# Startup schedule of the first batch pair unrolled by hand on TensorE, VectorE and ScalarE, weight and late-table loads spread between the row fetches, and the last pair's row transposes reordered

A Trainium2 kernel in raw Bass, reviewed for correctness before it was run.

## The reference

~~~python
import numpy as np
import jax
import jax.numpy as jnp
def _softmax(x, axis=-1):
    return jax.nn.softmax(x, axis=axis)
def _gelu(x):
    return jax.nn.gelu(x, approximate=True)
def _silu(x):
    return jax.nn.silu(x)
def _sigmoid(x):
    return jax.nn.sigmoid(x)
def _layernorm(x, axis=-1, eps=1e-05):
    m = jnp.mean(x, axis=axis, keepdims=True)
    v = jnp.var(x, axis=axis, keepdims=True)
    return (x - m) / jnp.sqrt(v + eps)
def _scatter_add(tgt, idx, src, axis=0):
    return tgt.at[idx].add(src)
def _segment_sum(src, seg, n):
    return jax.ops.segment_sum(src, seg, n)
kernel_name = 'mk_dlrm_tower_d1_rec_r8_011a5e'
def setup_inputs(seed: int=0):
    np.random.seed(seed)
    _w = jnp.asarray
    def _rec_inputs():
        import jax
        import jax.numpy as jnp
        _tk = jax.random.key(seed)
        ids = jnp.stack([jax.random.randint(jax.random.fold_in(_tk, 200 + f), (2048,), 0, v, jnp.int32) for f, v in enumerate([1000, 1250, 12500, 1250, 125000, 1250, 12500, 1000, 1000, 1250, 1000, 12500, 1250, 12500, 1000, 1250, 12500, 1000, 1000, 1000, 12500, 1250, 1000, 1000, 1250, 1000])], axis=1)
        tbl_0 = 0.05 * jax.random.normal(jax.random.fold_in(_tk, 500 + 0), (1000, 128), jnp.float32)
        tbl_1 = 0.05 * jax.random.normal(jax.random.fold_in(_tk, 500 + 1), (1250, 128), jnp.float32)
        tbl_2 = 0.05 * jax.random.normal(jax.random.fold_in(_tk, 500 + 2), (12500, 128), jnp.float32)
        tbl_3 = 0.05 * jax.random.normal(jax.random.fold_in(_tk, 500 + 3), (1250, 128), jnp.float32)
        tbl_4 = 0.05 * jax.random.normal(jax.random.fold_in(_tk, 500 + 4), (125000, 128), jnp.float32)
        tbl_5 = 0.05 * jax.random.normal(jax.random.fold_in(_tk, 500 + 5), (1250, 128), jnp.float32)
        tbl_6 = 0.05 * jax.random.normal(jax.random.fold_in(_tk, 500 + 6), (12500, 128), jnp.float32)
        tbl_7 = 0.05 * jax.random.normal(jax.random.fold_in(_tk, 500 + 7), (1000, 128), jnp.float32)
        tbl_8 = 0.05 * jax.random.normal(jax.random.fold_in(_tk, 500 + 8), (1000, 128), jnp.float32)
        tbl_9 = 0.05 * jax.random.normal(jax.random.fold_in(_tk, 500 + 9), (1250, 128), jnp.float32)
        tbl_10 = 0.05 * jax.random.normal(jax.random.fold_in(_tk, 500 + 10), (1000, 128), jnp.float32)
        tbl_11 = 0.05 * jax.random.normal(jax.random.fold_in(_tk, 500 + 11), (12500, 128), jnp.float32)
        tbl_12 = 0.05 * jax.random.normal(jax.random.fold_in(_tk, 500 + 12), (1250, 128), jnp.float32)
        tbl_13 = 0.05 * jax.random.normal(jax.random.fold_in(_tk, 500 + 13), (12500, 128), jnp.float32)
        tbl_14 = 0.05 * jax.random.normal(jax.random.fold_in(_tk, 500 + 14), (1000, 128), jnp.float32)
        tbl_15 = 0.05 * jax.random.normal(jax.random.fold_in(_tk, 500 + 15), (1250, 128), jnp.float32)
        tbl_16 = 0.05 * jax.random.normal(jax.random.fold_in(_tk, 500 + 16), (12500, 128), jnp.float32)
        tbl_17 = 0.05 * jax.random.normal(jax.random.fold_in(_tk, 500 + 17), (1000, 128), jnp.float32)
        tbl_18 = 0.05 * jax.random.normal(jax.random.fold_in(_tk, 500 + 18), (1000, 128), jnp.float32)
        tbl_19 = 0.05 * jax.random.normal(jax.random.fold_in(_tk, 500 + 19), (1000, 128), jnp.float32)
        tbl_20 = 0.05 * jax.random.normal(jax.random.fold_in(_tk, 500 + 20), (12500, 128), jnp.float32)
        tbl_21 = 0.05 * jax.random.normal(jax.random.fold_in(_tk, 500 + 21), (1250, 128), jnp.float32)
        tbl_22 = 0.05 * jax.random.normal(jax.random.fold_in(_tk, 500 + 22), (1000, 128), jnp.float32)
        tbl_23 = 0.05 * jax.random.normal(jax.random.fold_in(_tk, 500 + 23), (1000, 128), jnp.float32)
        tbl_24 = 0.05 * jax.random.normal(jax.random.fold_in(_tk, 500 + 24), (1250, 128), jnp.float32)
        tbl_25 = 0.05 * jax.random.normal(jax.random.fold_in(_tk, 500 + 25), (1000, 128), jnp.float32)
        _rk = jax.random.fold_in(_tk, 7)
        r_dense_output = -0.000520686 + 1.00062 * jax.random.normal(jax.random.fold_in(_rk, 101), (2048, 128), jnp.float32)
        W_top1 = 0.0405887 * jax.random.normal(jax.random.fold_in(_tk, 801), (607, 512), jnp.float32)
        W_top2 = 0.0441942 * jax.random.normal(jax.random.fold_in(_tk, 802), (512, 256), jnp.float32)
        W_top3 = 0.0625 * jax.random.normal(jax.random.fold_in(_tk, 803), (256, 1), jnp.float32)
        b_top1 = jnp.zeros((512,), jnp.float32)
        b_top2 = jnp.zeros((256,), jnp.float32)
        return (r_dense_output, ids, tbl_0, tbl_1, tbl_2, tbl_3, tbl_4, tbl_5, tbl_6, tbl_7, tbl_8, tbl_9, tbl_10, tbl_11, tbl_12, tbl_13, tbl_14, tbl_15, tbl_16, tbl_17, tbl_18, tbl_19, tbl_20, tbl_21, tbl_22, tbl_23, tbl_24, tbl_25, W_top1, b_top1, W_top2, b_top2, W_top3)
    r_dense_output, ids, tbl_0, tbl_1, tbl_2, tbl_3, tbl_4, tbl_5, tbl_6, tbl_7, tbl_8, tbl_9, tbl_10, tbl_11, tbl_12, tbl_13, tbl_14, tbl_15, tbl_16, tbl_17, tbl_18, tbl_19, tbl_20, tbl_21, tbl_22, tbl_23, tbl_24, tbl_25, W_top1, b_top1, W_top2, b_top2, W_top3 = _rec_inputs()
    def _L0_rec_setup():
        import jax, jax.numpy as jnp
        import numpy as np
        B, NUM_SPARSE, D = (2048, 26, 128)
        key = jax.random.key(seed)
        k1, k2 = jax.random.split(key)
        dense_output = jax.random.normal(k1, (B, D), dtype=jnp.float32)
        embeddings = jax.random.normal(k2, (B, NUM_SPARSE, D), dtype=jnp.float32)
        return {'dense_output': dense_output, 'embeddings': embeddings}
    _L0_rec_all = _L0_rec_setup()
    _L0_rec_in = {k: v for k, v in _L0_rec_all.items() if k in ()}
    del _L0_rec_all
    return {'r_dense_output': r_dense_output, 'ids': ids, 'tbl_0': tbl_0, 'tbl_1': tbl_1, 'tbl_2': tbl_2, 'tbl_3': tbl_3, 'tbl_4': tbl_4, 'tbl_5': tbl_5, 'tbl_6': tbl_6, 'tbl_7': tbl_7, 'tbl_8': tbl_8, 'tbl_9': tbl_9, 'tbl_10': tbl_10, 'tbl_11': tbl_11, 'tbl_12': tbl_12, 'tbl_13': tbl_13, 'tbl_14': tbl_14, 'tbl_15': tbl_15, 'tbl_16': tbl_16, 'tbl_17': tbl_17, 'tbl_18': tbl_18, 'tbl_19': tbl_19, 'tbl_20': tbl_20, 'tbl_21': tbl_21, 'tbl_22': tbl_22, 'tbl_23': tbl_23, 'tbl_24': tbl_24, 'tbl_25': tbl_25, 'W_top1': W_top1, 'b_top1': b_top1, 'W_top2': W_top2, 'b_top2': b_top2, 'W_top3': W_top3}
def reference(r_dense_output, ids, tbl_0, tbl_1, tbl_2, tbl_3, tbl_4, tbl_5, tbl_6, tbl_7, tbl_8, tbl_9, tbl_10, tbl_11, tbl_12, tbl_13, tbl_14, tbl_15, tbl_16, tbl_17, tbl_18, tbl_19, tbl_20, tbl_21, tbl_22, tbl_23, tbl_24, tbl_25, W_top1, b_top1, W_top2, b_top2, W_top3):
    import jax
    import jax.numpy as jnp
    def _L0_rec_ref(dense_output, embeddings):
        import jax, jax.numpy as jnp
        import numpy as np
        B, NUM_SPARSE, D = (2048, 26, 128)
        combined = jnp.concatenate([dense_output[:, None, :], embeddings], axis=1)
        interactions = jnp.einsum('bfd,bgd->bfg', combined, combined)
        F = combined.shape[1]
        iu, ju = jnp.triu_indices(F, k=1)
        interactions_flat = interactions[:, iu, ju]
        return jnp.concatenate([dense_output, interactions_flat], axis=1)
    e = jnp.stack([tbl_0[ids[:, 0]], tbl_1[ids[:, 1]], tbl_2[ids[:, 2]], tbl_3[ids[:, 3]], tbl_4[ids[:, 4]], tbl_5[ids[:, 5]], tbl_6[ids[:, 6]], tbl_7[ids[:, 7]], tbl_8[ids[:, 8]], tbl_9[ids[:, 9]], tbl_10[ids[:, 10]], tbl_11[ids[:, 11]], tbl_12[ids[:, 12]], tbl_13[ids[:, 13]], tbl_14[ids[:, 14]], tbl_15[ids[:, 15]], tbl_16[ids[:, 16]], tbl_17[ids[:, 17]], tbl_18[ids[:, 18]], tbl_19[ids[:, 19]], tbl_20[ids[:, 20]], tbl_21[ids[:, 21]], tbl_22[ids[:, 22]], tbl_23[ids[:, 23]], tbl_24[ids[:, 24]], tbl_25[ids[:, 25]]], axis=1)
    z = _L0_rec_ref(r_dense_output, e)
    z = z.reshape(z.shape[0], -1)
    h = jnp.concatenate([z, r_dense_output], axis=1)
    h = jnp.maximum(h @ W_top1 + b_top1, 0.0)
    h = jnp.maximum(h @ W_top2 + b_top2, 0.0)
    y = h @ W_top3
    return y
_drawn_inputs = setup_inputs
def setup_inputs(seed=0):
    import zlib
    import numpy as np
    out = dict(_drawn_inputs(seed))
    spreads = {'b_top1': (0.0, 0.1), 'b_top2': (0.0, 0.1)}
    factors = {}
    for name, (base, spread) in spreads.items():
        noise = np.random.default_rng([zlib.crc32(name.encode()), seed]).standard_normal(out[name].shape)
        drawn = base * np.exp(spread * noise) if base else spread * noise
        out[name] = jnp.asarray(drawn.astype(out[name].dtype))
    for name, factor in factors.items():
        out[name] = (out[name] * factor).astype(out[name].dtype)
    return out
~~~

## The kernel before

This version passed the check below.

~~~python
from contextlib import ExitStack
import concourse.bass as bass
from concourse import mybir
F32 = mybir.dt.float32
F32R = mybir.dt.float32r
U32 = mybir.dt.uint32
F16 = mybir.dt.float16
I32 = mybir.dt.int32
ALU = mybir.AluOpType
ACT = mybir.ActivationFunctionType
P = 128
D = 128
TABLE_ROWS = [1000, 1250, 12500, 1250, 125000, 1250, 12500, 1000, 1000, 1250, 1000, 12500, 1250,
              12500, 1000, 1250, 12500, 1000, 1000, 1000, 12500, 1250, 1000, 1000, 1250, 1000]
SELECTED = [0, 7, 8, 10, 14, 17, 18]
FETCHED = [f for f in range(len(TABLE_ROWS)) if f not in SELECTED]
SLOTS = [0] + [1 + f for f in SELECTED] + [1 + f for f in FETCHED]
LATE = SELECTED[5:]
F = len(SLOTS)
K_MAX = (F - 1) // 2
PAIRS = F * (F - 1) // 2
ZC = 3
ZK = PAIRS // ZC
SUB = 32
QUADS = P // SUB
GM = P - SUB + F
ROWS = 1000
CHUNKS = 8
CR = ROWS // CHUNKS
PARTS = 2
LEADING = 0xFFFFF000
STAGES = 4
RING = 3
NS = len(SELECTED)
NL = len(LATE)
NE = NS - NL
NF = len(FETCHED)
S0 = 1 + NS
GROUP_SIZES = [4, 4, 4, 4, 2, 1]
GROUPS = [(S0 + sum(GROUP_SIZES[:g]), S0 + sum(GROUP_SIZES[:g + 1])) for g in range(len(GROUP_SIZES))]
NG = len(GROUPS)
assert GROUPS[-1][1] == F
GRAMS = 4
GB = SUB // GRAMS
TURNS = NG + 1
SKIPPED = 2
BANKS = 2
def group_turn(i, u, g):
    if isinstance(i, int) and i == 0:
        return SKIPPED + u * NG + g
    return i * (2 * TURNS) + (u * TURNS + (g + 1 if g else 0))
def pairs_turn(i, u, last=False):
    return i * (2 * TURNS) + (2 * TURNS + u if last else (u + 2) * TURNS + 1)
def turn_bank(u, g, first):
    return group_turn(0, u, g) % BANKS if first else (u * TURNS + (g + 1 if g else 0)) % BANKS
def pairs_bank(u, last):
    return pairs_turn(0, u, last) % BANKS
def pair_rows():
    first = {}
    n = D
    for a in range(F):
        for b in range(a + 1, F):
            first[a, b] = n
            n += 1
    rows = []
    for k in range(1, K_MAX + 1):
        for f in range(F):
            a, b = SLOTS[f], SLOTS[(f + k) % F]
            rows.append(first[min(a, b), max(a, b)])
    return rows
def tower(nc, dense_t, ids_fetched, ids_selected, tables, w1_pairs, w1_dense, w2, w3, b1, b2, out):
    B = dense_t.shape[1]
    H1 = w1_dense.shape[2]
    H2 = w2.shape[1]
    C1 = H1 // P
    N = 2 * P
    NP = B // N
    ROW = CHUNKS * D
    assert (C1, GRAMS, NG, NS, NL) == (4, 4, 6, 7, 2)
    with ExitStack() as ctx:
        def sb(name, shape, dt):
            return ctx.enter_context(nc.sbuf_tensor(name, shape, dt))
        def psum(name, shape):
            return ctx.enter_context(nc.psum_tensor(name, shape, F32))
        def sem(name):
            return ctx.enter_context(nc.semaphore(name))
        ident = sb("ident", [P, P], F32)
        row_i = sb("row_i", [CR, 1], I32)
        row_id = sb("row_id", [CR, 1], F32)
        w1z = sb("w1z", [ZK, ZC, H1], F32)
        w1ab = sb("w1ab", [P, 2, H1], F32)
        w1d = sb("w1d", [P, H1], F32)
        w2s = sb("w2s", [P, C1, H2], F32)
        b1s = sb("b1s", [P, C1], F32)
        w3s = sb("w3s", [P, H2], F32)
        b2s = sb("b2s", [P, H2], F32)
        parts = sb("parts", [CR, NS, PARTS, ROW], F32R)
        idx = sb("idx", [P, 2, NF + NL], I32)
        late_rows = sb("late_rows", [P, 2, NL, D], F32)
        rows = sb("rows", [P, 2, NF, D], F32)
        ids_b = sb("ids_b", [CR, NS, N], I32)
        ids_s = sb("ids_s", [CR, NS, N], F16)
        onehot = sb("onehot", [CR, RING, CHUNKS, N], F32R)
        staged = sb("staged", [P, S0, N], F32)
        feat = sb("feat", [P, 2, P, SUB], F32)
        gram = sb("gram", [P, 2, F, SUB], F32)
        z = sb("z", [P, 2, F + K_MAX, SUB], F32)
        pairs = sb("pairs", [P, 2, K_MAX, F], F32)
        zt = sb("zt", [P, ZC + 1, N], F32)
        h1 = sb("h1", [P, C1, N], F32)
        h2 = sb("h2", [P, 2, H2], F32)
        h2w = sb("h2w", [P, 2, H2], F32)
        y = sb("y", [P, B // P], F32)
        yt = sb("yt", [B // P, P], F32)
        staging = feat[0:CR, 1, :, :].rearrange("p s f -> p (s f)")
        tables_s = [staging[:, k * ROW:(k + 1) * ROW] for k in range(STAGES)]
        leading = [z[0:CR, :, :, :].rearrange("p u g f -> p (u g f)")[:, k * ROW:(k + 1) * ROW]
                   for k in range(2)]
        late_table = h1[0:CR, :, :].rearrange("p c n -> p (c n)")
        late_leading = sb("late_leading", [CR, ROW], F32)[:, :]
        turn_ps = psum("turn_ps", [P, 2, 512])
        gram_ps = psum("gram_ps", [P, 2, GB * P])
        pick_ps = psum("pick_ps", [P, 512])[:, 0:N]
        mlp_ps = psum("mlp_ps", [P, 512])[:, 0:N]
        ids_in = [sem(f"ids_in{u}") for u in range(2)]
        rows_in = [[sem(f"rows_in{u}_{g}") for g in range(NG)] for u in range(2)]
        late_in = [sem(f"late_in{u}") for u in range(2)]
        ids_b_in = sem("ids_b_in")
        staged_in = sem("staged_in")
        zt_in = sem("zt_in")
        table_in = [sem(f"table_in{o}") for o in range(NS)]
        w1z_in = sem("w1z_in")
        w1ab_in = sem("w1ab_in")
        mlp_in = sem("mlp_in")
        y_out = sem("y_out")
        pool_passed = sem("pool_passed")
        sp_passed = sem("sp_passed")
        ident_zero = sem("ident_zero")
        ident_done = sem("ident_done")
        row_i_done = sem("row_i_done")
        row_id_done = sem("row_id_done")
        feat_zero = sem("feat_zero")
        w1d_done = sem("w1d_done")
        leading_done = sem("leading_done")
        high_done = sem("high_done")
        low_done = sem("low_done")
        late_turned = sem("late_turned")
        late_taken = sem("late_taken")
        turned = sem("turned")
        turn_taken = sem("turn_taken")
        staged_taken = sem("staged_taken")
        ids_s_done = sem("ids_s_done")
        onehot_done = sem("onehot_done")
        picked = sem("picked")
        pick_taken = sem("pick_taken")
        grammed = sem("grammed")
        gram_taken = sem("gram_taken")
        z_done = sem("z_done")
        pairs_done = sem("pairs_done")
        hidden = sem("hidden")
        hidden_taken = sem("hidden_taken")
        second = sem("second")
        second_taken = sem("second_taken")
        scored = sem("scored")
        y_turned = sem("y_turned")
        yt_done = sem("yt_done")
        rows_free = TURNS * 2
        def columns(half):
            return slice(0, N) if half is None else slice(half * P, (half + 1) * P)
        block = ctx.enter_context(nc.Block())
        @block.sync
        def _(sp):
            def load_ids(i, u):
                sp.dma_start(idx[:, u, :], ids_fetched[bass.ds(i * N + u * P, P), :])\
                    .then_inc(ids_in[u], 16)
            def load_ids_b(i):
                sp.dma_start(ids_b[:, :, :], ids_selected[:, bass.ds(i * N, N)]
                             .rearrange("(a t) n -> a t n", a=1).to_broadcast([CR, NS, N]))\
                    .then_inc(ids_b_in, 16)
            def load_dense(i):
                sp.dma_start(staged[:, 0, :], dense_t[:, bass.ds(i * N, N)]).then_inc(staged_in, 16)
            def load_zt(i):
                sp.dma_start(zt[:, ZC, :], dense_t[:, bass.ds(i * N, N)]).then_inc(zt_in, 16)
            load_ids(0, 0)
            load_ids_b(0)
            def load_table(o):
                sp.dma_start(tables_s[o % STAGES] if o < NE else late_table, tables[SELECTED[o]].rearrange("(r c) d -> r (c d)", c=CHUNKS))\
                    .then_inc(table_in[o], 16)
            for o in range(STAGES):
                load_table(o)
                if o == 0:
                    load_ids(0, 1)
            load_dense(0)
            load_zt(0)
            for o in range(STAGES, NE):
                sp.wait_ge(low_done, o - STAGES + 1)
                load_table(o)
            sp.wait_ge(ids_s_done, 1)
            load_ids_b(1)
            sp.wait_ge(rows_in[0][NG - 1], 16 * (GROUPS[-1][1] - GROUPS[-1][0]))
            load_table(NE)
            sp.dma_start(w1ab[:, :, :], w1_dense.rearrange("a k n -> k a n")).then_inc(w1ab_in, 16)
            sp.dma_start(w1z[:, :, :], w1_pairs.rearrange("(c k) n -> k c n", c=ZC)).then_inc(w1z_in, 16)
            sp.dma_start(w2s[:, :, :], w2.rearrange("(c k) n -> k c n", c=C1)).then_inc(mlp_in, 16)
            sp.dma_start(w3s[:, :], w3.to_broadcast([P, H2])).then_inc(mlp_in, 16)
            sp.dma_start(b1s[:, :], b1).then_inc(mlp_in, 16)
            sp.dma_start(b2s[:, :], b2.to_broadcast([P, H2])).then_inc(mlp_in, 16)
            last_group = 16 * (GROUPS[-1][1] - GROUPS[-1][0])
            def next_ids(i, u):
                sp.wait_ge(rows_in[u][NG - 1], i * last_group + last_group)
                sp.sem_inc(sp_passed, 1)
                load_ids(i + 1, u)
            def next_dense(i):
                sp.wait_ge(staged_taken, i * 2 + 2)
                sp.sem_inc(sp_passed, 1)
                load_dense(i + 1)
            def next_ids_b(i):
                sp.wait_ge(ids_s_done, i + 2)
                sp.sem_inc(sp_passed, 1)
                load_ids_b(i + 2)
            def pair(i):
                next_ids(i, 0)
                next_dense(i)
                next_ids(i, 1)
                sp.wait_ge(hidden, i * C1)
                sp.sem_inc(sp_passed, 1)
                load_zt(i)
            next_ids(0, 0)
            next_dense(0)
            next_ids(0, 1)
            for o in range(NE + 1, NS):
                sp.wait_ge(low_done, o)
                load_table(o)
            next_ids_b(0)
            with sp.Fori(1, NP - 2) as i:
                pair(i)
                next_ids_b(i)
            pair(NP - 2)
            sp.wait_ge(hidden, (NP - 1) * C1)
            load_zt(NP - 1)
            sp.wait_ge(yt_done, 1)
            sp.dma_start(out.rearrange("(t p) a -> t (p a)", p=P), yt[:, :]).then_inc(y_out, 16)
            sp.wait_ge(y_out, 16)
        @block.gpsimd
        def _(pool):
            pool.memset(ident[:, :], 0.0).then_inc(ident_zero, 1)
            pool.wait_ge(ident_zero, 1)
            pool.affine_select(out=ident[:, :], in_=ident[:, :], compare_op=ALU.not_equal, fill=1.0,
                               base=0, pattern=[[-1, P]], channel_multiplier=1).then_inc(ident_done, 1)
            pool.iota(row_i[:, :], pattern=[[0, 1]], base=0, channel_multiplier=CHUNKS)\
                .then_inc(row_i_done, 1)
            def fetch(to, u, n, table, landed):
                pool.indirect_dma_start(to, None, tables[table],
                                        bass.IndirectOffsetOnAxis(ap=idx[:, u, n:n + 1], axis=0))\
                    .then_inc(landed, 16)
            def fetch_tile(i, u, first=False):
                pool.wait_ge(ids_in[u], i * 16 + 16)
                if not first:
                    pool.sem_inc(pool_passed, 1)
                for g, (a, b) in enumerate(GROUPS):
                    if not first:
                        pool.wait_ge(turned, i * (2 * TURNS) + (u * TURNS + g + SKIPPED + 1))
                        pool.sem_inc(pool_passed, 1)
                    for s in range(a, b):
                        fetch(rows[:, u, s - S0, :], u, s - S0, FETCHED[s - S0], rows_in[u][g])
                    if first and g == NG // 2:
                        for n in range(NL):
                            fetch(late_rows[:, u, n, :], u, NF + n, LATE[n], late_in[u])
            for u in range(2):
                fetch_tile(0, u, first=True)
            with pool.Fori(1, NP) as i:
                for u in range(2):
                    fetch_tile(i, u)
        @block.tensor
        def _(pe):
            def turn_rows(i, u, g, first=False):
                a, b = GROUPS[g]
                bank = turn_bank(u, g, first)
                pe.wait_ge(rows_in[u][g], i * (16 * (b - a)) + 16 * (b - a))
                pe.wait_ge(turn_taken, group_turn(i, u, g) + 1)
                for s in range(a, b):
                    t = pe.transpose(turn_ps[:, bank, (s - a) * P:(s - a + 1) * P],
                                     rows[:, u, s - S0, :], ident[:, :])
                t.then_inc(turned, 1)
            def gram_blocks(i, u, c, first=False):
                if c == 0:
                    pe.wait_ge(turn_taken, group_turn(i, u, NG - 1) + (BANKS + 1))
                    pe.wait_ge(staged_taken, i * 2 + (u + 1))
                    if first:
                        pe.wait_ge(late_taken, u + 1)
                pe.wait_ge(gram_taken, i * (2 * GRAMS) + (u * GRAMS + c + 1))
                for k in range(GB):
                    j = c * GB + k
                    m = pe.matmul(gram_ps[0:GM, c % 2, k * P:k * P + QUADS * F]
                                  .rearrange("p (s g) -> p s g", s=QUADS),
                                  feat[:, u, j * QUADS:(j + 1) * QUADS, :].rearrange("d s f -> d (s f)")[:, 0:GM],
                                  feat[:, u, j * QUADS:(j + 1) * QUADS, 0:F],
                                  start=True, stop=True)
                m.then_inc(grammed, 1)
            def turn_pairs(i, u, last=False):
                pe.wait_ge(pairs_done, i * 2 + (u + 1))
                pe.wait_ge(turn_taken, pairs_turn(i, u, last) + 1)
                flat = pairs[:, u, :, :].rearrange("p k f -> p (k f)")
                for c in range(ZC):
                    t = pe.transpose(turn_ps[0:ZK, pairs_bank(u, last), c * P:(c + 1) * P],
                                     flat[:, c * ZK:(c + 1) * ZK], ident[:, :])
                t.then_inc(turned, 1)
            def pick(i, o):
                pe.wait_ge(onehot_done, i * NS + (o + 1))
                pe.wait_ge(pick_taken, i * NS + (o + 1))
                for c in range(CHUNKS):
                    for q in range(PARTS):
                        m = pe.matmul(pick_ps, parts[:, o, q, c * D:(c + 1) * D],
                                      onehot[:, o % RING, c, :], start=(c == 0 and q == 0),
                                      stop=(c == CHUNKS - 1 and q == PARTS - 1))
                m.then_inc(picked, 1)
            def layer1(i, n, ps=mlp_ps, half=None, last=False):
                x = columns(half)
                if n == 0:
                    pe.wait_ge(turn_taken, pairs_turn(i, 0 if half == 0 else 1, last) + (BANKS + 1))
                    pe.wait_ge(zt_in, i * 16 + 16)
                for c in range(ZC):
                    pe.matmul(ps[:, x], w1z[:, c, n * P:(n + 1) * P], zt[0:ZK, c, x],
                              start=(c == 0), stop=False)
                pe.matmul(ps[:, x], w1d[:, n * P:(n + 1) * P], zt[:, ZC, x],
                          start=False, stop=True).then_inc(hidden, 1)
            def layer1_in_turn(i, n):
                if n == 0:
                    pe.wait_ge(second_taken, i * 2 + 1)
                else:
                    pe.wait_ge(hidden_taken, i * C1 + n)
                layer1(i, n)
            def layer2(i, u, ps=mlp_ps):
                for c in range(C1):
                    m = pe.matmul(ps, h1[:, c, u * P:(u + 1) * P], w2s[:, c, :],
                                  start=(c == 0), stop=(c == C1 - 1))
                m.then_inc(second, 1)
            def layer2_in_turn(i, u):
                if u == 0:
                    pe.wait_ge(hidden_taken, i * C1 + C1)
                else:
                    pe.wait_ge(second_taken, i * 2 + 2)
                layer2(i, u)
            def turn_late(u):
                pe.wait_ge(late_in[u], 16 * NL)
                if u > 0:
                    pe.wait_ge(late_taken, u)
                for n in range(NL):
                    t = pe.transpose(mlp_ps[:, n * P:(n + 1) * P], late_rows[:, u, n, :], ident[:, :])
                t.then_inc(late_turned, 1)
            def wait_parts(o):
                pe.wait_ge(high_done, o + 1)
                pe.wait_ge(low_done, o + 1)
            pe.sem_inc(turned, rows_free + SKIPPED)
            pe.wait_ge(ident_done, 1)
            for o in range(NE):
                turn_rows(0, 0, o, first=True)
                wait_parts(o)
                pick(0, o)
            turn_late(0)
            pe.wait_ge(picked, NE)
            pe.sem_inc(picked, NL)
            for g in range(NE, NG):
                turn_rows(0, 0, g, first=True)
            def pair(i, first=False):
                gram_blocks(i, 0, 0, first)
                turn_rows(i, 1, 0, first)
                gram_blocks(i, 0, 1)
                if not first:
                    turn_pairs(i - 1, 1)
                turn_rows(i, 1, 1, first)
                gram_blocks(i, 0, 2)
                if not first:
                    layer1_in_turn(i - 1, 0)
                turn_rows(i, 1, 2, first)
                gram_blocks(i, 0, 3)
                if not first:
                    layer1_in_turn(i - 1, 1)
                turn_rows(i, 1, 3, first)
                pick(i + 1, 0)
                if not first:
                    layer1_in_turn(i - 1, 2)
                turn_rows(i, 1, 4, first)
                pick(i + 1, 1)
                if first:
                    turn_late(1)
                turn_rows(i, 1, 5, first)
                if not first:
                    layer1_in_turn(i - 1, 3)
                gram_blocks(i, 1, 0, first)
                pick(i + 1, 2)
                turn_rows(i + 1, 0, 0)
                gram_blocks(i, 1, 1)
                turn_pairs(i, 0)
                pick(i + 1, 3)
                turn_rows(i + 1, 0, 1)
                gram_blocks(i, 1, 2)
                pick(i + 1, 4)
                if not first:
                    layer2_in_turn(i - 1, 0)
                turn_rows(i + 1, 0, 2)
                gram_blocks(i, 1, 3)
                if first:
                    wait_parts(5)
                pick(i + 1, 5)
                turn_rows(i + 1, 0, 3)
                turn_rows(i + 1, 0, 4)
                if first:
                    wait_parts(6)
                pick(i + 1, 6)
                turn_rows(i + 1, 0, 5)
                if not first:
                    layer2_in_turn(i - 1, 1)
            pair(0, first=True)
            pe.wait_ge(w1z_in, 16)
            pe.wait_ge(w1d_done, 1)
            pe.wait_ge(mlp_in, 64)
            with pe.Fori(1, NP - 1) as i:
                pair(i)
            i = NP - 1
            gram_blocks(i, 0, 0)
            turn_rows(i, 1, 0)
            gram_blocks(i, 0, 1)
            turn_pairs(i - 1, 1)
            turn_rows(i, 1, 1)
            gram_blocks(i, 0, 2)
            pe.wait_ge(second_taken, (i - 1) * 2 + 1)
            layer1(i - 1, 0)
            turn_rows(i, 1, 2)
            gram_blocks(i, 0, 3)
            pe.wait_ge(pick_taken, NP * NS + 1)
            layer1(i - 1, 1, ps=pick_ps)
            turn_rows(i, 1, 3)
            pe.wait_ge(hidden_taken, (i - 1) * C1 + 1)
            layer1(i - 1, 2)
            turn_rows(i, 1, 4)
            pe.wait_ge(hidden_taken, (i - 1) * C1 + 2)
            layer1(i - 1, 3, ps=pick_ps)
            pe.wait_ge(hidden_taken, (i - 1) * C1 + C1)
            layer2(i - 1, 0)
            layer2(i - 1, 1, ps=pick_ps)
            turn_rows(i, 1, 5)
            gram_blocks(i, 1, 0)
            gram_blocks(i, 1, 1)
            turn_pairs(i, 0, last=True)
            gram_blocks(i, 1, 2)
            gram_blocks(i, 1, 3)
            pe.wait_ge(second_taken, i * 2)
            layer1(i, 0, half=0, last=True)
            pe.wait_ge(second_taken, i * 2 + 1)
            layer1(i, 1, ps=pick_ps, half=0)
            pe.wait_ge(hidden_taken, i * C1 + 1)
            layer1(i, 2, half=0)
            pe.wait_ge(hidden_taken, i * C1 + 2)
            layer1(i, 3, ps=pick_ps, half=0)
            turn_pairs(i, 1, last=True)
            pe.wait_ge(hidden_taken, i * C1 + C1)
            layer2(i, 0)
            layer1(i, 0, ps=pick_ps, half=1, last=True)
            pe.wait_ge(second_taken, i * 2 + 2)
            layer1(i, 1, half=1)
            pe.wait_ge(hidden_taken, (i + 1) * C1 + 1)
            layer1(i, 2, ps=pick_ps, half=1)
            pe.wait_ge(hidden_taken, (i + 1) * C1 + 2)
            layer1(i, 3, half=1)
            pe.wait_ge(hidden_taken, (i + 1) * C1 + C1)
            layer2(i, 1, ps=pick_ps)
            pe.wait_ge(scored, NP * 2)
            pe.transpose(mlp_ps[0:B // P, 0:P], y[:, :], ident[:, :]).then_inc(y_turned, 1)
        @block.vector
        def _(dve):
            def convert_ids(i):
                dve.wait_ge(ids_b_in, i * 16 + 16)
                dve.tensor_scalar(ids_s[:, :, :], ids_b[:, :, :], row_id[:, 0:1], None, ALU.subtract)\
                    .then_inc(ids_s_done, 1)
            def make_onehot(i, o, first=False):
                dve.wait_ge(ids_s_done, i + 1)
                if o >= RING:
                    dve.wait_ge(picked, i * NS + (o - RING + 1))
                elif not first:
                    before = max(k for k in range(NS) if k % RING == o)
                    dve.wait_ge(picked, i * NS - (NS - before - 1))
                for c in range(CHUNKS):
                    t = dve.tensor_scalar(onehot[:, o % RING, c, :], ids_s[:, o, :], float(c),
                                          None, ALU.is_equal)
                t.then_inc(onehot_done, 1)
            def cut_leading(o, table, to):
                dve.wait_ge(table_in[o], 16)
                dve.tensor_scalar(to.bitcast(U32), table.bitcast(U32), LEADING, None, ALU.bitwise_and)\
                    .then_inc(leading_done, 1)
            def make_low(o, table, cut):
                dve.wait_ge(leading_done, o + 1)
                dve.tensor_tensor(parts[:, o, 1, :], table, cut, ALU.subtract).then_inc(low_done, 1)
            def place_late(u):
                dve.wait_ge(late_turned, u + 1)
                dve.tensor_copy(feat[:, u, :, S0 - NL:S0].rearrange("d p s -> d s p"),
                                mlp_ps[:, 0:NL * P].rearrange("d (s p) -> d s p", p=P)).then_inc(late_taken, 1)
            def place_staged(i, u, first=False):
                dve.wait_ge(pick_taken, i * NS + (NS + 1))
                dve.wait_ge(staged_in, i * 16 + 16)
                slots = S0 - NL if first else S0
                dve.tensor_copy(feat[:, u, :, 0:slots].rearrange("d p s -> d s p"),
                                staged[:, 0:slots, u * P:(u + 1) * P]).then_inc(staged_taken, 1)
            def place_rows(i, u, g, first=False):
                a, b = GROUPS[g]
                dve.wait_ge(turned, group_turn(i, u, g) + (rows_free + 1))
                dve.tensor_copy(feat[:, u, :, a:b].rearrange("d p s -> d s p"),
                                turn_ps[:, turn_bank(u, g, first), 0:(b - a) * P]
                                .rearrange("d (s p) -> d s p", p=P)).then_inc(turn_taken, 1)
            def make_z(i, u):
                dve.wait_ge(gram_taken, i * (2 * GRAMS) + ((u + 1) * GRAMS + 2))
                dve.transpose(z[:, u, 0:F, :], gram[:, u, :, :])
                dve.transpose(z[:, u, F:F + K_MAX, :], gram[:, u, 0:K_MAX, :]).then_inc(z_done, 1)
                dve.wait_ge(z_done, i * 2 + (u + 3))
                flat = z[:, u, :, :].rearrange("p g f -> p (g f)")
                diagonals = bass.AP(flat.tensor, flat.offset + SUB,
                                    [list(flat.ap[0]), [SUB, K_MAX], [SUB + 1, F]])
                dve.tensor_copy(pairs[:, u, :, :], diagonals).then_inc(pairs_done, 1)
            def place_pairs(i, u, last=False):
                dve.wait_ge(turned, pairs_turn(i, u, last) + (rows_free + 1))
                dve.tensor_copy(zt[0:ZK, 0:ZC, u * P:(u + 1) * P].rearrange("k c (j s) -> k c s j", s=QUADS),
                                turn_ps[0:ZK, pairs_bank(u, last), 0:ZC * P]
                                .rearrange("k (c s j) -> k c s j", c=ZC, s=QUADS))\
                    .then_inc(turn_taken, 1)
            dve.sem_inc(turn_taken, BANKS + SKIPPED)
            for u in range(2):
                dve.memset(gram[:, u, :, :], 0.0).then_inc(z_done, 1)
            dve.memset(feat[:, 0, :, F:SUB], 0.0).then_inc(feat_zero, 1)
            dve.wait_ge(row_i_done, 1)
            dve.tensor_copy(row_id[:, :], row_i[:, :]).then_inc(row_id_done, 1)
            dve.wait_ge(row_id_done, 1)
            convert_ids(0)
            for o in range(NE):
                if o >= 2:
                    dve.wait_ge(high_done, o - 1)
                cut_leading(o, tables_s[o % STAGES], leading[o % 2])
                make_onehot(0, o, first=True)
                make_low(o, tables_s[o % STAGES], leading[o % 2])
                if o > 0:
                    place_rows(0, 0, o - 1, first=True)
            dve.wait_ge(onehot_done, NE)
            dve.sem_inc(onehot_done, NL)
            place_rows(0, 0, NE - 1, first=True)
            place_late(0)
            for g in range(NE, NG):
                place_rows(0, 0, g, first=True)
            place_staged(0, 0, first=True)
            dve.memset(feat[:, 1, :, F:SUB], 0.0).then_inc(feat_zero, 1)
            def score(i, u, ps=mlp_ps):
                dve.wait_ge(second, i * 2 + (u + 1))
                dve.tensor_tensor(h2[:, u, :], ps, b2s[:, :], ALU.add).then_inc(second_taken, 1)
                dve.wait_ge(second_taken, i * 2 + (u + 2))
                dve.scalar_tensor_tensor(h2w[:, u, :], h2[:, u, :], 0.0, w3s[:, :], ALU.max, ALU.mult,
                                         accum_out=y[:, bass.ds(i * 2 + u, 1)]).then_inc(scored, 1)
            def pair(i, first=False):
                place_rows(i, 1, 0, first)
                if not first:
                    place_staged(i, 1)
                    place_pairs(i - 1, 1)
                else:
                    place_staged(i, 1, first)
                place_rows(i, 1, 1, first)
                convert_ids(i + 1)
                make_onehot(i + 1, 0)
                place_rows(i, 1, 2, first)
                make_onehot(i + 1, 1)
                place_rows(i, 1, 3, first)
                make_onehot(i + 1, 2)
                make_z(i, 0)
                place_rows(i, 1, 4, first)
                if first:
                    place_late(1)
                place_rows(i, 1, 5, first)
                make_onehot(i + 1, 3)
                if first:
                    dve.wait_ge(w1ab_in, 16)
                    dve.tensor_tensor(w1d[:, :], w1ab[:, 0, :], w1ab[:, 1, :], ALU.add).then_inc(w1d_done, 1)
                place_rows(i + 1, 0, 0)
                make_onehot(i + 1, 4)
                place_pairs(i, 0)
                place_rows(i + 1, 0, 1)
                make_onehot(i + 1, 5)
                if first:
                    cut_leading(5, late_table, late_leading)
                place_rows(i + 1, 0, 2)
                if first:
                    make_low(5, late_table, late_leading)
                if not first:
                    score(i - 1, 0)
                make_onehot(i + 1, 6)
                if first:
                    dve.wait_ge(high_done, 6)
                    cut_leading(6, late_table, late_leading)
                    make_low(6, late_table, late_leading)
                place_rows(i + 1, 0, 3)
                place_rows(i + 1, 0, 4)
                place_rows(i + 1, 0, 5)
                place_staged(i + 1, 0)
                make_z(i, 1)
                if not first:
                    score(i - 1, 1)
            dve.sem_inc(second_taken, 1)
            pair(0, first=True)
            dve.wait_ge(mlp_in, 64)
            with dve.Fori(1, NP - 1) as i:
                pair(i)
            i = NP - 1
            place_staged(i, 1)
            place_rows(i, 1, 0)
            place_pairs(i - 1, 1)
            for g in range(1, 4):
                place_rows(i, 1, g)
            make_z(i, 0)
            place_rows(i, 1, 4)
            score(i - 1, 0)
            score(i - 1, 1, ps=pick_ps)
            place_rows(i, 1, 5)
            place_pairs(i, 0, last=True)
            make_z(i, 1)
            place_pairs(i, 1, last=True)
            score(i, 0)
            score(i, 1, ps=pick_ps)
            dve.wait_ge(y_turned, 1)
            dve.tensor_copy(yt[:, :], mlp_ps[0:B // P, 0:P]).then_inc(yt_done, 1)
        @block.scalar
        def _(act):
            def keep_grams(i, u, c):
                if c == 0:
                    act.wait_ge(z_done, i * 2 + (u + 1))
                act.wait_ge(grammed, i * (2 * GRAMS) + (u * GRAMS + c + 1))
                blocks = gram_ps[:, c % 2, :].rearrange("p (j x) -> p j x", j=GB)
                for s in range(QUADS):
                    q = slice(s * SUB, s * SUB + F)
                    t = act.activation(gram[q, u, :, c * GB:(c + 1) * GB].rearrange("p g j -> p j g"),
                                       blocks[q, :, s * F:(s + 1) * F], ACT.Copy)
                t.then_inc(gram_taken, 1)
            def keep_pick(i, o):
                act.wait_ge(picked, i * NS + (o + 1))
                act.activation(staged[:, 1 + o, :], pick_ps, ACT.Copy).then_inc(pick_taken, 1)
            def keep_hidden(i, n, ps=mlp_ps, half=None):
                x = columns(half)
                act.wait_ge(hidden, i * C1 + (n + 1 + (C1 if half == 1 else 0)))
                act.activation(h1[:, n, x], ps[:, x], ACT.Relu, bias=b1s[:, n:n + 1]).then_inc(hidden_taken, 1)
            def make_high(o, cut):
                act.wait_ge(leading_done, o + 1)
                act.activation(parts[:, o, 0, :], cut, ACT.Copy).then_inc(high_done, 1)
            act.sem_inc(gram_taken, 2)
            act.sem_inc(pick_taken, 1)
            for o in range(NE):
                make_high(o, leading[o % 2])
                if o > 0:
                    keep_pick(0, o - 1)
            keep_pick(0, NE - 1)
            act.wait_ge(pick_taken, NE + 1)
            act.sem_inc(pick_taken, NL)
            def pair(i, first=False):
                keep_grams(i, 0, 0)
                keep_grams(i, 0, 1)
                keep_grams(i, 0, 2)
                if not first:
                    keep_hidden(i - 1, 0)
                keep_grams(i, 0, 3)
                if not first:
                    keep_hidden(i - 1, 1)
                act.wait_ge(staged_taken, i * 2 + 2)
                keep_pick(i + 1, 0)
                if not first:
                    keep_hidden(i - 1, 2)
                keep_pick(i + 1, 1)
                if not first:
                    keep_hidden(i - 1, 3)
                keep_grams(i, 1, 0)
                keep_pick(i + 1, 2)
                keep_grams(i, 1, 1)
                keep_pick(i + 1, 3)
                keep_grams(i, 1, 2)
                keep_pick(i + 1, 4)
                if first:
                    make_high(5, late_leading)
                keep_grams(i, 1, 3)
                if first:
                    make_high(6, late_leading)
                keep_pick(i + 1, 5)
                keep_pick(i + 1, 6)
            pair(0, first=True)
            act.wait_ge(mlp_in, 64)
            with act.Fori(1, NP - 1) as i:
                pair(i)
            i = NP - 1
            keep_grams(i, 0, 0)
            keep_grams(i, 0, 1)
            keep_grams(i, 0, 2)
            keep_hidden(i - 1, 0)
            keep_grams(i, 0, 3)
            keep_hidden(i - 1, 1, ps=pick_ps)
            keep_hidden(i - 1, 2)
            keep_hidden(i - 1, 3, ps=pick_ps)
            for c in range(GRAMS):
                keep_grams(i, 1, c)
            for half in range(2):
                for n in range(C1):
                    keep_hidden(i, n, ps=pick_ps if (n + half) % 2 else mlp_ps, half=half)
def kernel(**inputs):
    import numpy as np
    import concourse.bacc as bacc
    from concourse.bass_utils import run_bass_kernel_spmd as run
    a = {k: np.asarray(v) for k, v in inputs.items()}
    ids, w1 = a["ids"], a["W_top1"]
    arrays = {
        "dense_t": a["r_dense_output"].T,
        "ids_fetched": ids[:, FETCHED + LATE],
        "ids_selected": ids[:, SELECTED].T,
        "w1_pairs": w1[pair_rows()],
        "w1_dense": np.stack([w1[:D], w1[D + PAIRS:]]),
        "w2": a["W_top2"],
        "w3": a["W_top3"].reshape(1, -1),
        "b1": a["b_top1"].reshape(-1, P).T,
        "b2": a["b_top2"].reshape(1, -1),
    }
    arrays |= {f"tbl_{f}": a[f"tbl_{f}"] for f in range(len(TABLE_ROWS))}
    arrays = {k: np.ascontiguousarray(v) for k, v in arrays.items()}
    nc = bacc.Bacc("TRN2", target_bir_lowering=False, num_devices=1)
    ap = {k: nc.dram_tensor(k, v.shape, mybir.dt.from_np(v.dtype), kind="ExternalInput").ap()
          for k, v in arrays.items()}
    out = nc.dram_tensor("y_out_dram", (ids.shape[0], 1), F32, kind="ExternalOutput").ap()
    tower(nc, ap["dense_t"], ap["ids_fetched"], ap["ids_selected"],
          [ap[f"tbl_{f}"] for f in range(len(TABLE_ROWS))], ap["w1_pairs"], ap["w1_dense"],
          ap["w2"], ap["w3"], ap["b1"], ap["b2"], out)
    return run(nc, [arrays], core_ids=[0]).results[0]["y_out_dram"]
~~~

## The change

The first pair of batch tiles gets its own hand-written order on TensorE, VectorE and ScalarE instead of sharing `pair` through `first` flags. One-hot picks and the split of table 5 begin sooner, and work that is not ready yet waits until later. SyncE issues the late tables and MLP weights in steps, each behind a landed group of embedding rows, so that large loads do not crowd the row fetches. In the last pair, all row transposes and placements come before the second-layer scoring of the previous pair.

~~~diff
--- before.py
+++ after.py
@@ -196,16 +196,8 @@
                 sp.wait_ge(low_done, o - STAGES + 1)
                 load_table(o)
             sp.wait_ge(ids_s_done, 1)
             load_ids_b(1)
-            sp.wait_ge(rows_in[0][NG - 1], 16 * (GROUPS[-1][1] - GROUPS[-1][0]))
-            load_table(NE)
-            sp.dma_start(w1ab[:, :, :], w1_dense.rearrange("a k n -> k a n")).then_inc(w1ab_in, 16)
-            sp.dma_start(w1z[:, :, :], w1_pairs.rearrange("(c k) n -> k c n", c=ZC)).then_inc(w1z_in, 16)
-            sp.dma_start(w2s[:, :, :], w2.rearrange("(c k) n -> k c n", c=C1)).then_inc(mlp_in, 16)
-            sp.dma_start(w3s[:, :], w3.to_broadcast([P, H2])).then_inc(mlp_in, 16)
-            sp.dma_start(b1s[:, :], b1).then_inc(mlp_in, 16)
-            sp.dma_start(b2s[:, :], b2.to_broadcast([P, H2])).then_inc(mlp_in, 16)
             last_group = 16 * (GROUPS[-1][1] - GROUPS[-1][0])
             def next_ids(i, u):
                 sp.wait_ge(rows_in[u][NG - 1], i * last_group + last_group)
                 sp.sem_inc(sp_passed, 1)
@@ -224,14 +216,27 @@
                 next_ids(i, 1)
                 sp.wait_ge(hidden, i * C1)
                 sp.sem_inc(sp_passed, 1)
                 load_zt(i)
+            def after_rows(u, g):
+                sp.wait_ge(rows_in[u][g], 16 * (GROUPS[g][1] - GROUPS[g][0]))
+            after_rows(0, NG - 1)
+            load_table(NE)
             next_ids(0, 0)
+            after_rows(1, 0)
+            sp.dma_start(w1ab[:, :, :], w1_dense.rearrange("a k n -> k a n")).then_inc(w1ab_in, 16)
             next_dense(0)
+            after_rows(1, 1)
+            sp.wait_ge(low_done, NE + 1)
+            load_table(NE + 1)
+            after_rows(1, 2)
+            sp.dma_start(w1z[:, :, :], w1_pairs.rearrange("(c k) n -> k c n", c=ZC)).then_inc(w1z_in, 16)
+            after_rows(1, 3)
+            sp.dma_start(w2s[:, :, :], w2.rearrange("(c k) n -> k c n", c=C1)).then_inc(mlp_in, 16)
+            sp.dma_start(b1s[:, :], b1).then_inc(mlp_in, 16)
             next_ids(0, 1)
-            for o in range(NE + 1, NS):
-                sp.wait_ge(low_done, o)
-                load_table(o)
+            sp.dma_start(w3s[:, :], w3.to_broadcast([P, H2])).then_inc(mlp_in, 16)
+            sp.dma_start(b2s[:, :], b2.to_broadcast([P, H2])).then_inc(mlp_in, 16)
             next_ids_b(0)
             with sp.Fori(1, NP - 2) as i:
                 pair(i)
                 next_ids_b(i)
@@ -361,58 +366,75 @@
             pe.wait_ge(picked, NE)
             pe.sem_inc(picked, NL)
             for g in range(NE, NG):
                 turn_rows(0, 0, g, first=True)
-            def pair(i, first=False):
-                gram_blocks(i, 0, 0, first)
-                turn_rows(i, 1, 0, first)
+            def pair(i):
+                gram_blocks(i, 0, 0)
+                turn_rows(i, 1, 0)
                 gram_blocks(i, 0, 1)
-                if not first:
-                    turn_pairs(i - 1, 1)
-                turn_rows(i, 1, 1, first)
+                turn_pairs(i - 1, 1)
+                turn_rows(i, 1, 1)
                 gram_blocks(i, 0, 2)
-                if not first:
-                    layer1_in_turn(i - 1, 0)
-                turn_rows(i, 1, 2, first)
+                layer1_in_turn(i - 1, 0)
+                turn_rows(i, 1, 2)
                 gram_blocks(i, 0, 3)
-                if not first:
-                    layer1_in_turn(i - 1, 1)
-                turn_rows(i, 1, 3, first)
+                layer1_in_turn(i - 1, 1)
+                turn_rows(i, 1, 3)
                 pick(i + 1, 0)
-                if not first:
-                    layer1_in_turn(i - 1, 2)
-                turn_rows(i, 1, 4, first)
+                layer1_in_turn(i - 1, 2)
+                turn_rows(i, 1, 4)
                 pick(i + 1, 1)
-                if first:
-                    turn_late(1)
-                turn_rows(i, 1, 5, first)
-                if not first:
-                    layer1_in_turn(i - 1, 3)
-                gram_blocks(i, 1, 0, first)
+                turn_rows(i, 1, 5)
+                layer1_in_turn(i - 1, 3)
+                gram_blocks(i, 1, 0)
                 pick(i + 1, 2)
                 turn_rows(i + 1, 0, 0)
                 gram_blocks(i, 1, 1)
                 turn_pairs(i, 0)
                 pick(i + 1, 3)
                 turn_rows(i + 1, 0, 1)
                 gram_blocks(i, 1, 2)
                 pick(i + 1, 4)
-                if not first:
-                    layer2_in_turn(i - 1, 0)
+                layer2_in_turn(i - 1, 0)
                 turn_rows(i + 1, 0, 2)
                 gram_blocks(i, 1, 3)
-                if first:
-                    wait_parts(5)
                 pick(i + 1, 5)
                 turn_rows(i + 1, 0, 3)
                 turn_rows(i + 1, 0, 4)
-                if first:
-                    wait_parts(6)
                 pick(i + 1, 6)
                 turn_rows(i + 1, 0, 5)
-                if not first:
-                    layer2_in_turn(i - 1, 1)
-            pair(0, first=True)
+                layer2_in_turn(i - 1, 1)
+            gram_blocks(0, 0, 0, first=True)
+            turn_rows(0, 1, 0, first=True)
+            gram_blocks(0, 0, 1)
+            pick(1, 0)
+            gram_blocks(0, 0, 2)
+            turn_rows(0, 1, 1, first=True)
+            pick(1, 1)
+            gram_blocks(0, 0, 3)
+            turn_rows(0, 1, 2, first=True)
+            pick(1, 2)
+            turn_rows(0, 1, 3, first=True)
+            pick(1, 3)
+            turn_late(1)
+            turn_rows(0, 1, 4, first=True)
+            turn_rows(0, 1, 5, first=True)
+            pick(1, 4)
+            gram_blocks(0, 1, 0, first=True)
+            turn_rows(1, 0, 0)
+            gram_blocks(0, 1, 1)
+            turn_pairs(0, 0)
+            turn_rows(1, 0, 1)
+            gram_blocks(0, 1, 2)
+            turn_rows(1, 0, 2)
+            gram_blocks(0, 1, 3)
+            wait_parts(5)
+            pick(1, 5)
+            turn_rows(1, 0, 3)
+            turn_rows(1, 0, 4)
+            wait_parts(6)
+            pick(1, 6)
+            turn_rows(1, 0, 5)
             pe.wait_ge(w1z_in, 16)
             pe.wait_ge(w1d_done, 1)
             pe.wait_ge(mlp_in, 64)
             with pe.Fori(1, NP - 1) as i:
@@ -432,15 +454,15 @@
             layer1(i - 1, 1, ps=pick_ps)
             turn_rows(i, 1, 3)
             pe.wait_ge(hidden_taken, (i - 1) * C1 + 1)
             layer1(i - 1, 2)
-            turn_rows(i, 1, 4)
             pe.wait_ge(hidden_taken, (i - 1) * C1 + 2)
             layer1(i - 1, 3, ps=pick_ps)
+            turn_rows(i, 1, 4)
+            turn_rows(i, 1, 5)
             pe.wait_ge(hidden_taken, (i - 1) * C1 + C1)
             layer2(i - 1, 0)
             layer2(i - 1, 1, ps=pick_ps)
-            turn_rows(i, 1, 5)
             gram_blocks(i, 1, 0)
             gram_blocks(i, 1, 1)
             turn_pairs(i, 0, last=True)
             gram_blocks(i, 1, 2)
@@ -551,57 +573,71 @@
                 dve.tensor_tensor(h2[:, u, :], ps, b2s[:, :], ALU.add).then_inc(second_taken, 1)
                 dve.wait_ge(second_taken, i * 2 + (u + 2))
                 dve.scalar_tensor_tensor(h2w[:, u, :], h2[:, u, :], 0.0, w3s[:, :], ALU.max, ALU.mult,
                                          accum_out=y[:, bass.ds(i * 2 + u, 1)]).then_inc(scored, 1)
-            def pair(i, first=False):
-                place_rows(i, 1, 0, first)
-                if not first:
-                    place_staged(i, 1)
-                    place_pairs(i - 1, 1)
-                else:
-                    place_staged(i, 1, first)
-                place_rows(i, 1, 1, first)
+            def pair(i):
+                place_rows(i, 1, 0)
+                place_staged(i, 1)
+                place_pairs(i - 1, 1)
+                place_rows(i, 1, 1)
                 convert_ids(i + 1)
                 make_onehot(i + 1, 0)
-                place_rows(i, 1, 2, first)
+                place_rows(i, 1, 2)
                 make_onehot(i + 1, 1)
-                place_rows(i, 1, 3, first)
+                place_rows(i, 1, 3)
                 make_onehot(i + 1, 2)
                 make_z(i, 0)
-                place_rows(i, 1, 4, first)
-                if first:
-                    place_late(1)
-                place_rows(i, 1, 5, first)
+                place_rows(i, 1, 4)
+                place_rows(i, 1, 5)
                 make_onehot(i + 1, 3)
-                if first:
-                    dve.wait_ge(w1ab_in, 16)
-                    dve.tensor_tensor(w1d[:, :], w1ab[:, 0, :], w1ab[:, 1, :], ALU.add).then_inc(w1d_done, 1)
                 place_rows(i + 1, 0, 0)
                 make_onehot(i + 1, 4)
                 place_pairs(i, 0)
                 place_rows(i + 1, 0, 1)
                 make_onehot(i + 1, 5)
-                if first:
-                    cut_leading(5, late_table, late_leading)
                 place_rows(i + 1, 0, 2)
-                if first:
-                    make_low(5, late_table, late_leading)
-                if not first:
-                    score(i - 1, 0)
+                score(i - 1, 0)
                 make_onehot(i + 1, 6)
-                if first:
-                    dve.wait_ge(high_done, 6)
-                    cut_leading(6, late_table, late_leading)
-                    make_low(6, late_table, late_leading)
                 place_rows(i + 1, 0, 3)
                 place_rows(i + 1, 0, 4)
                 place_rows(i + 1, 0, 5)
                 place_staged(i + 1, 0)
                 make_z(i, 1)
-                if not first:
-                    score(i - 1, 1)
+                score(i - 1, 1)
             dve.sem_inc(second_taken, 1)
-            pair(0, first=True)
+            place_staged(0, 1, first=True)
+            convert_ids(1)
+            place_rows(0, 1, 0, first=True)
+            make_onehot(1, 0)
+            make_onehot(1, 1)
+            place_rows(0, 1, 1, first=True)
+            make_onehot(1, 2)
+            cut_leading(5, late_table, late_leading)
+            place_rows(0, 1, 2, first=True)
+            make_low(5, late_table, late_leading)
+            make_z(0, 0)
+            make_onehot(1, 3)
+            place_rows(0, 1, 3, first=True)
+            make_onehot(1, 4)
+            place_late(1)
+            place_rows(0, 1, 4, first=True)
+            place_rows(0, 1, 5, first=True)
+            place_rows(1, 0, 0)
+            place_pairs(0, 0)
+            place_rows(1, 0, 1)
+            dve.wait_ge(high_done, 6)
+            cut_leading(6, late_table, late_leading)
+            make_onehot(1, 5)
+            make_low(6, late_table, late_leading)
+            place_rows(1, 0, 2)
+            make_onehot(1, 6)
+            place_rows(1, 0, 3)
+            place_rows(1, 0, 4)
+            dve.wait_ge(w1ab_in, 16)
+            dve.tensor_tensor(w1d[:, :], w1ab[:, 0, :], w1ab[:, 1, :], ALU.add).then_inc(w1d_done, 1)
+            place_rows(1, 0, 5)
+            place_staged(1, 0)
+            make_z(0, 1)
             dve.wait_ge(mlp_in, 64)
             with dve.Fori(1, NP - 1) as i:
                 pair(i)
             i = NP - 1
@@ -611,11 +647,11 @@
             for g in range(1, 4):
                 place_rows(i, 1, g)
             make_z(i, 0)
             place_rows(i, 1, 4)
+            place_rows(i, 1, 5)
             score(i - 1, 0)
             score(i - 1, 1, ps=pick_ps)
-            place_rows(i, 1, 5)
             place_pairs(i, 0, last=True)
             make_z(i, 1)
             place_pairs(i, 1, last=True)
             score(i, 0)
@@ -652,38 +688,47 @@
                     keep_pick(0, o - 1)
             keep_pick(0, NE - 1)
             act.wait_ge(pick_taken, NE + 1)
             act.sem_inc(pick_taken, NL)
-            def pair(i, first=False):
+            def pair(i):
                 keep_grams(i, 0, 0)
                 keep_grams(i, 0, 1)
                 keep_grams(i, 0, 2)
-                if not first:
-                    keep_hidden(i - 1, 0)
+                keep_hidden(i - 1, 0)
                 keep_grams(i, 0, 3)
-                if not first:
-                    keep_hidden(i - 1, 1)
+                keep_hidden(i - 1, 1)
                 act.wait_ge(staged_taken, i * 2 + 2)
                 keep_pick(i + 1, 0)
-                if not first:
-                    keep_hidden(i - 1, 2)
+                keep_hidden(i - 1, 2)
                 keep_pick(i + 1, 1)
-                if not first:
-                    keep_hidden(i - 1, 3)
+                keep_hidden(i - 1, 3)
                 keep_grams(i, 1, 0)
                 keep_pick(i + 1, 2)
                 keep_grams(i, 1, 1)
                 keep_pick(i + 1, 3)
                 keep_grams(i, 1, 2)
                 keep_pick(i + 1, 4)
-                if first:
-                    make_high(5, late_leading)
                 keep_grams(i, 1, 3)
-                if first:
-                    make_high(6, late_leading)
                 keep_pick(i + 1, 5)
                 keep_pick(i + 1, 6)
-            pair(0, first=True)
+            keep_grams(0, 0, 0)
+            keep_grams(0, 0, 1)
+            act.wait_ge(staged_taken, 2)
+            keep_pick(1, 0)
+            keep_grams(0, 0, 2)
+            keep_pick(1, 1)
+            keep_grams(0, 0, 3)
+            make_high(5, late_leading)
+            keep_pick(1, 2)
+            keep_pick(1, 3)
+            keep_pick(1, 4)
+            keep_grams(0, 1, 0)
+            keep_grams(0, 1, 1)
+            keep_grams(0, 1, 2)
+            keep_grams(0, 1, 3)
+            make_high(6, late_leading)
+            keep_pick(1, 5)
+            keep_pick(1, 6)
             act.wait_ge(mlp_in, 64)
             with act.Fori(1, NP - 1) as i:
                 pair(i)
             i = NP - 1
~~~

## The check

The check is the build for the chip, then a run in the instruction-level simulator with its race detector on. The run must end, and the outputs must be finite and agree with the reference within bounds. The ways it can end:

A. it passes
B. a data race: two accesses to the same memory (SBUF, PSUM or DRAM) that nothing orders, a PSUM bank conflict among them
C. a semaphore race: a wait that different increments can meet, or an increment or clear that is not ordered with a wait and can change what the wait sees
D. deadlock or hang: instructions wait on each other for ever, whether the build finds the cycle, the simulator stops, or the run times out
E. NaN or inf turns up in an output or on the way
F. wrong values: finite, but they differ from the reference by more than the check allows
G. a read of memory that was never written or still holds another tile's data, or an access out of bounds
H. the build refuses the kernel: no space, an operand or instruction that the hardware rules do not allow, or a check of the builder such as low-precision accumulation
I. the chip stops the program with an error

## The review, before the run

**Turn counters and banks.** For i=0, `group_turn` gives 2–7 (u=0) and 8–13 (u=1). Then come 14 for (1,0,0), 15 for `pairs_turn(0,0)`, and 16–20 for (1,0,1..5). The new TensorE and VectorE listings both follow 8, 9, …, 20. After turn t is placed, `turn_taken` is t+3. A transpose for turn t waits for t+1, so turn t−2 has left its bank. Banks alternate.

**One-hot ring and picks.** Both `picked` and `onehot_done` stand at 7 after their `sem_inc` of `NL`.
- `make_onehot(1, 3..6)` waits for `picked` 8, 9, 10, 11, which are picks (1,0) to (1,3). Each is the previous user of its slot.
- `pick(1, o)` needs `pick_taken` 8+o. It starts at 8 and ScalarE's `keep_pick` calls run in order.
- `place_staged(1, 0)` needs 15, which is 8+7.

**Deadlock.** Walking the new prologue:
- `keep_pick(1, 1)` now precedes `keep_grams(0, 0, 3)`, and TensorE issues `pick(1, 1)` before that gram.
- `make_z(0, 0)` needs `gram_taken` 6, which is 2 plus four grams. None of those depends on later VectorE work.
- `gram_blocks(0, 1, 0, first=True)` needs `turn_taken` 16, `staged_taken` 2 and `late_taken` 2. VectorE supplies all three before `place_rows(1, 0, 0)`.
- `cut_leading(6)` needs table 6. SyncE loads it after `staged_taken` 2, `rows_in[1][1]` and `low_done` 6, all produced earlier.
- `keep_pick(1, 5)` sits behind `make_high(6)`, which needs `leading_done` 7. `cut_leading(6)` comes before `place_rows(1, 0, 2)` and needs none of picks 5 or 6.

No cycle found.

**SyncE waits.** `after_rows` waits for 64 on groups 0–3 and 16 on group 5, which is the full count of their DMAs. The next increments of `rows_in[1][g]` need `ids_in[1]` at 32. That comes from `load_ids(1, 1)`, issued after these waits, so no partial or later increment can stand in. `mlp_in` still receives four increments of 16.

**Reused buffers.**
- `late_table` is `h1`. Table 6 overwrites it only after `low_done` 6, so the cut and subtraction of table 5 are done. `keep_hidden` writes `h1` after `wait_parts(6)` on TensorE.
- `late_leading` is recut after `high_done` 6. The VectorE read by `make_low(5)` is ordered through `low_done`, the table-6 load and `table_in[6]`.
- `feat[:, 1]` doubles as table staging. `place_staged(0, 1, first=True)` now comes first, but `pick_taken` 8 implies that all five staged tables were split and picked.
- `z` holds `leading`. `gram_taken` 6 follows `make_high(4)` in ScalarE order.
- `ids_s` is rewritten by `convert_ids(1)` after `dve.wait_ge(onehot_done, NE)`.
- `staged[:, 1, :]` is overwritten only after `act.wait_ge(staged_taken, 2)`.
- `mlp_ps`: `turn_late(1)` waits for `late_taken` 1. The first `layer1` follows the gram that waited for 2.

**Moved `place_staged(0, 1)`.** TensorE's wait for `staged_taken` 1 may now find 2. One engine increments it in order and the wait is `>=`, like SyncE's existing `low_done` waits, so this is harmless.

**Tail.** Turns are 105, 106 (pairs 6,1), 107–111, 112, 113. `turn_rows(7, 1, 5)` needs `turn_taken` 112, supplied by placement of turn 109 before `make_z(7, 0)`. That `make_z` needs `gram_taken` 62, and gram (7,0,3) is already issued. VectorE places turn 111 before `score(6, 0)`, matching TensorE, which transposes it before `layer2`. `layer2` needs `hidden_taken` 28, so both PSUM tiles are drained.

**Steady loop, numerics, space.** With the `first` branches removed, each `pair` body equals the old non-first path. No arithmetic, dtype, shape or allocation changed. `feat`'s padding columns are zeroed before `staged_taken` reaches 2.

**Least trust.** The SyncE prologue, where table 6 and the id loads now share one in-order stream with several new waits. The chain above closes it.

Chances: A 0.88, B 0.04, C 0.03, D 0.02, E 0.005, F 0.01, G 0.005, H 0.005, I 0.005.

Forecast: A

## The result

The version passed the check.

## Which parts matter

Each of these was run through the same check:

- the change without its part at lines 200 to 233 (from `sp.wait_ge(rows_in[0][NG - 1], 16 * (GROUPS[-1][1] - GROUPS[-1][0]))`) of the kernel before: passed the check
- the change without its part at lines 555 to 594 (from `def pair(i, first=False):`) of the kernel before: passed the check

## Why

The riskiest part is the new startup, where three engines received separate hand-written orders that must interlock. No earlier failing version is shown, so the counts below and the passing runs carry the explanation.

**Picks against row turns.** In the new TensorE order, `pick(1, 0)` and `gram_blocks(0, 0, 2)` stand before `turn_rows(0, 1, 1, first=True)`. `pick(1, 0)` waits for `onehot_done` 8, and the counter stands at 7 after `dve.sem_inc(onehot_done, NL)`. VectorE therefore has to run `make_onehot(1, 0)` before it blocks on turn 9, and it does: `make_onehot(1, 0)` and `make_onehot(1, 1)` precede `place_rows(0, 1, 1, first=True)`.

The old VectorE order placed that row group first. Read against the new TensorE order, it would close a cycle. TensorE waits at `pick(1, 0)` for the later `make_onehot`. VectorE waits at `place_rows` for the later `turn_rows`. This mixture was not run.

**Turn banks.** Startup turns 8 to 20 are issued and placed in the same order. After turn t is placed, `turn_taken` is t+3, and turn t waits for t+1. The earlier user of its bank, turn t−2, has therefore been copied out. Swapping `place_pairs(0, 0)` and `place_rows(1, 0, 1)` on VectorE alone would make the count name the wrong bank. Not run.

**ScalarE order.** `keep_pick(1, 0)` and `keep_pick(1, 1)` now precede `keep_grams(0, 0, 2)` and `keep_grams(0, 0, 3)` respectively, and TensorE issues the picks before those grams too. `act.wait_ge(staged_taken, 2)` protects `staged`. `place_staged(0, 1, first=True)` meets it early and needs no row turn of the second tile.

**The late tables.** Both use `late_table`, which is `h1`, and `late_leading`.
- `sp.wait_ge(low_done, NE + 1)` waits for 6, so table 5 has been cut and subtracted before table 6 lands.
- `dve.wait_ge(high_done, 6)` keeps the second cut behind ScalarE's read of the first.
- Without the `low_done` wait, the table-6 load would be unordered with VectorE's reads of table 5. The `high_done` wait is not the only ordering of the second cut: `make_high(5)` also precedes `keep_pick(1, 2)` in ScalarE order, and `pick(1, 3)`, `turn_late(1)` and `place_late(1)` follow from that. Neither removal was run.
- `wait_parts(6)` on TensorE keeps the hidden layer out of `h1` until both tables are split.

**SyncE waits.** `after_rows` waits for 64 on groups of four and 16 on the last group, each group's full total. The DMA page of the Trainium skill says that an intermediate count does not tell which bytes have landed. The next increments of `rows_in[1][g]` need `load_ids(1, 1)`, which comes after these waits in `next_ids(0, 1)`. The same holds for `rows_in[0]` and `next_ids(0, 0)`.

**Tail.** Turn 111 needs `turn_taken` 112, which VectorE reaches by placing turn 109, before `make_z(7, 0)`. VectorE places turn 111 ahead of `score(i - 1, 0)`, and TensorE transposes it ahead of `layer2(i - 1, 0)`.

**What the runs settle.** With lines 200 to 233 restored, SyncE used its old load order and the check still passed. The new compute orders therefore do not need the new load order to pass this check.

The second run restored lines 555 to 594. Counted from the hunk header, that range covers most of VectorE's `def pair` and stops before `pair(0, first=True)`. The new startup stayed, and the loop's non-first path is the same either way, so the run is close to a rewrite of unused branches. It says nothing about the startup order.

No run isolates the TensorE, ScalarE or tail parts, and nothing printed shows whether the change is faster.

## On a chip

The simulator pass covers the orderings its race detector follows; no chip run is shown, so behaviour under real DMA and engine timing stays open. The PSUM page of the Trainium skill says that two engines in one bank and quadrant at once raise an error on the chip. By reading the code, the waits on `turn_taken`, `gram_taken`, `pick_taken`, `late_taken`, `hidden_taken`, `second_taken` and `scored`, with the matching waits on the producers' counts, keep them apart here.

## The review in hindsight

The forecast of A was right. The deciding step was the walk through the startup across engines, together with the turn count: `group_turn` 8 to 13, then 14, 15 and 16 to 20, matched on TensorE and VectorE. The late-table chain through `low_done`, `high_done` and `table_in[6]` was also worked out correctly, as was the argument that `load_ids(1, 1)` follows the new SyncE waits.

There is one real gap. The review counts the waits of `make_onehot` on `picked`, but never writes out the reverse wait of `pick(1, o)` on `onehot_done`. The tightest new pairing rests on that wait: TensorE puts `pick(1, 0)` before `turn_rows(0, 1, 1, first=True)`, so VectorE must put `make_onehot(1, 0)` before the matching `place_rows`. "No cycle found" holds, but that pair is not shown. Likewise `keep_pick(1, 0)` moving ahead of `keep_grams(0, 0, 2)` goes unmentioned in the deadlock walk; of these two moves only that of `keep_pick(1, 1)` is named, and `act.wait_ge(staged_taken, 2)` appears only under reused buffers, as the guard of `staged`.

Calling the SyncE startup the least trusted place was cautious rather than wrong. The run with that part restored passed too.

## What to carry to other kernels

When one engine's order is rewritten by hand, list each pair of operations that changed places and check the partner engines' orders against the new one for a cycle, in both directions of every producer and consumer wait. When several DMAs share one semaphore, wait for their full total, and place the wait before whatever allows the next trip to increment it. Before drawing on a run with a part left out, count which lines the part covers: restoring a function body whose special branches are no longer called and whose other path is unchanged tests almost nothing.
